# A change to a kernel

A Trainium2 kernel in raw Bass. Each change is traced through the code before it is run; then its result is given, and at the end why.

## The inputs

The reference program's inputs, by name, type and shape:

~~~text
x: float32 [3125, 256]
src: int32 [53125]
dst: int32 [53125]
edge_weight: float32 [53125]
L0_gnn_W1: float32 [256, 8, 32]
L0_gnn_a_src1: float32 [8, 32]
L0_gnn_a_dst1: float32 [8, 32]
L0_gnn_b1: float32 [256]
L0_gnn_W2: float32 [256, 1, 256]
L0_gnn_a_src2: float32 [1, 256]
L0_gnn_a_dst2: float32 [1, 256]
L0_gnn_b2: float32 [256]
L0_ffn_gate_w: float32 [256, 8]
L0_ffn_gate_b: float32 [8]
L0_ffn_W1: float32 [8, 256, 512]
L0_ffn_b1: float32 [8, 512]
L0_ffn_W2: float32 [8, 512, 256]
L0_ffn_b2: float32 [8, 256]
L1_gnn_W: float32 [256, 256]
L1_gnn_b: float32 [256]
L1_ffn_gate_w: float32 [256, 8]
L1_ffn_gate_b: float32 [8]
L1_ffn_w1: float32 [8, 256, 1024]
L1_ffn_b1: float32 [8, 1024]
L1_ffn_w2: float32 [8, 1024, 256]
L1_ffn_b2: float32 [8, 256]
~~~

## The kernel

This version passes the check below. Parts that the changes do not touch are left out, as marked.

~~~python
from contextlib import ExitStack
import numpy as np
import concourse.bass as bass
from concourse import mybir
F32 = mybir.dt.float32
BF16 = mybir.dt.bfloat16
I32 = mybir.dt.int32
U8 = mybir.dt.uint8
ALU = mybir.AluOpType
ACT = mybir.ActivationFunctionType
AX = mybir.AxisListType
P = 128
N, D = 3125, 256
NT = -(-N // P)
NP = NT * P
E = 53125
ET = 416
# ... lines 18 to 46 left out
        self.engine, self.sem, self.count = engine, sem, 0
    def link(self, instruction):
        self.count += 1
        instruction.then_inc(self.sem, 1)
        self.engine.wait_ge(self.sem, self.count)
def load_rows(sp, dst, src, count, sem):
    full = count // P
# ... lines 54 to 67 left out
class Graph:
# ... lines 69 to 71 left out
    def semaphores(self, c):
        taken = []
        def sem(name):
            number = self.numbers[self.at % len(self.numbers)]
            taken.append(self.nc.alloc_semaphore(f"{name}_{self.at}", num=number))
            self.at += 1
            return taken[-1]
        c.callback(lambda: self.nc.clear_and_free_semaphores(taken))
        return sem
def constants(nc, g, ctx):
    sb = lambda n, s, d=F32: ctx.enter_context(nc.sbuf_tensor(n, s, d, allow_name_mangling=True))
# ... lines 83 to 87 left out
    g.before = sb("before", [P, P])
    g.ones = sb("ones", [P, P])
    with ExitStack() as c:
        s_iota = g.semaphores(c)("s_iota")
        with nc.Block() as block:
            @block.gpsimd
            def _(pool):
                pool.iota(g.iota_row[:], [[1, P]], base=0, channel_multiplier=0, allow_small_or_imprecise_dtypes=True).then_inc(s_iota, 1)
                pool.iota(g.iota_col[:], [[0, 1]], base=0, channel_multiplier=1, allow_small_or_imprecise_dtypes=True).then_inc(s_iota, 1)
                pool.iota(g.iota25[:], [[1, 32]], base=0, channel_multiplier=0, allow_small_or_imprecise_dtypes=True).then_inc(s_iota, 1)
            @block.vector
            def _(dve):
                dve.memset(g.ones[:], 1.0)
                dve.wait_ge(s_iota, 3)
# ... lines 102 to 108 stand in the diff
    g.weight = sb("weight", [P, ET])
    g.is_last = sb("is_last", [P, ET])
    g.src_idx = sb("src_idx", [P, ET], I32)
    g.parts_dram = nc.dram_tensor("parts_dram", (8, EP), BF16, kind="Internal").ap()
    with ExitStack() as c:
        rows = c.enter_context(nc.sbuf_tensor("rows", [P, 4, RG, P], I32, allow_name_mangling=True))
        rows_f = c.enter_context(nc.sbuf_tensor("rows_f", [P, 4, RG, P], F32, allow_name_mangling=True))
        parts = c.enter_context(nc.sbuf_tensor("parts", [P, 4, RG, P], I32, allow_name_mangling=True))
        parts_bf = c.enter_context(nc.sbuf_tensor("parts_bf", [P, 8, RG, P], BF16, allow_name_mangling=True))
# ... lines 118 to 125 stand in the diff
            @block.sync
            def _(sp):
                sp.wait_ge(s_padded, 4)
# ... lines 129 to 146 stand in the diff
                dve.tensor_scalar(parts[:, 0:2], rows[:, 0:2], P - 1, None, ALU.bitwise_and).then_inc(s_chain, 1)
                dve.tensor_scalar(parts[:, 2:4], rows[:, 0:2], 7, None, ALU.logical_shift_right).then_inc(s_chain, 1)
                dve.wait_ge(s_chain, 2)
                dve.tensor_copy(parts_bf[:, 0:2], parts[:, 0:2]).then_inc(s_low, 1)
                dve.tensor_scalar(centred[:], parts[:, 2:4], float(NT - 1), float(-MID), ALU.min, ALU.add).then_inc(s_chain, 1)
                dve.wait_ge(s_chain, 3)
                for s in range(2):
                    dve.tensor_tensor(parts_bf[:, 2 + 3 * s], centred[:, s], centred[:, s], ALU.mult).then_inc(s_low, 1)
                dve.tensor_copy(parts_bf[:, 3:7:3], centred[:]).then_inc(s_low, 1)
                dve.memset(parts_bf[:, 4:8:3], 1.0).then_inc(s_low, 1)
                dve.wait_ge(s_turned, 1)
                dve.tensor_copy(g.src_key[:], turned[:, 0, 0:ET])
                dve.tensor_copy(g.dst_key[:], turned[:, 1, 0:ET]).then_inc(s_chain, 1)
                dve.tensor_copy(g.weight[:], turned[:, 3, 0:ET])
                dve.tensor_scalar(g.src_idx[:], turned[:, 0, 0:ET], float(N - 1), None, ALU.min)
                dve.wait_ge(s_chain, 4)
                dve.tensor_tensor(g.is_last[:], turned[:, 2, 0:ET], g.dst_key[:], ALU.not_equal)
            @block.tensor
            def _(pe):
                pe.wait_ge(s_float, 1)
                for i in range(4):
                    for r in range(RG):
                        k = min(P, ET - r * P)
                        mm = pe.transpose(turned[:, i, r * P:r * P + k], rows_f[0:k, i, r, :], g.ident[0:k, 0:k])
                mm.then_inc(s_turned, 1)
def high_parts(nc, name, g, key, ctx):
    hot = ctx.enter_context(nc.sbuf_tensor(name, [P, ET, NT], U8))
    with ExitStack() as c:
        ki = c.enter_context(nc.sbuf_tensor("ki", [P, ET], I32, allow_name_mangling=True))
        hi = c.enter_context(nc.sbuf_tensor("hi", [P, ET], F32, allow_name_mangling=True))
        s = g.semaphores(c)("s_hi")
        with nc.Block() as block:
            @block.vector
            def _(dve):
                ch = Chain(dve, s)
                ch.link(dve.tensor_copy(ki[:], key[:]))
                ch.link(dve.tensor_scalar(ki[:], ki[:], 7, None, ALU.logical_shift_right))
                ch.link(dve.tensor_copy(hi[:], ki[:]))
                dve.tensor_tensor(hot[:], hi[:].unsqueeze(2).to_broadcast([P, ET, NT]),
                                  g.iota25[:, 0:NT].unsqueeze(1).to_broadcast([P, ET, NT]), ALU.is_equal)
    return hot
# ... lines 188 to 198 stand in the diff
        past = tb("past", [VG, VQ, NT])
        prod = tb("prod", [VG, VQ, NT])
        vi = tb("vi", [VG, VQ])
# ... lines 202 to 204 left out
        total = c.enter_context(nc.psum_tensor("total", [P, NT], F32, allow_name_mangling=True))
        sem = g.semaphores(c)
        s_part, s_total, s_vi, s_chain, s_spread, s_every = map(sem, ("s_part", "s_total", "s_vi", "s_chain", "s_spread", "s_every"))
        with nc.Block() as block:
            @block.gpsimd
            def _(pool):
                pool.iota(vi[:], [[VG, VQ]], base=0, channel_multiplier=1, allow_small_or_imprecise_dtypes=True).then_inc(s_vi, 1)
            @block.tensor
            def _(pe):
                pe.wait_ge(s_part, NT)
                pe.matmul(total[:], g.ones[:], part[:], start=True, stop=True).then_inc(s_total, 1)
                pe.wait_ge(s_spread, 1)
                for i in range(2):
                    mm = pe.matmul(everywhere[:, i, 0:V], g.ones[0:VG, :], spread[:, i].rearrange("p q v -> p (q v)"), start=True, stop=True)
                mm.then_inc(s_every, 1)
            @block.vector
            def _(dve):
# ... lines 222 to 230 left out
                start, first, last, nvis, vend, off, step = (work[:, i, :] for i in range(7))
# ... lines 232 to 250 left out
                ch.link(dve.tensor_tensor(prod[:], past[:], work[0:VG, 6, :].unsqueeze(1).to_broadcast(shape), ALU.mult))
# ... lines 252 to 254 left out
                ch.link(dve.tensor_tensor(spread[:], both[:].unsqueeze(3).to_broadcast([VG, 2, VQ, VG]),
                                          g.ident[0:VG, 0:VG].unsqueeze(1).unsqueeze(1).to_broadcast([VG, 2, VQ, VG]), ALU.mult))
                dve.sem_inc(s_spread, 1)
                ch.link(dve.memset(table[:], DUMMY))
                dve.wait_ge(s_every, 1)
# ... lines 260 to 266 stand in the diff
        stats = tb("stats", [P, NT, 6])
        mv = tb("mv", [P, NT, 2])
        std = tb("std", [P, NT])
        rstd = tb("rstd", [P, NT])
        turn = [c.enter_context(nc.psum_tensor(f"turn{i}", [P, KC * P], F32, allow_name_mangling=True)) for i in range(4)]
        sem = g.semaphores(c)
        s_var, s_eps, s_std, s_norm, s_turn, s_copied, s_chain = map(
            sem, ("s_var", "s_eps", "s_std", "s_norm", "s_turn", "s_copied", "s_chain"))
# ... lines 275 to 278 left out
            def _(pool):
                send(pool)
# ... lines 281 to 313 left out
            def _(pe):
                for t in range(NT):
                    pe.wait_ge(s_norm, t + 1)
                    if t >= 4:
                        pe.wait_ge(s_copied, t - 3)
                    for k in range(KC):
                        mm = pe.transpose(turn[t % 4][:, k * P:(k + 1) * P], norm[:, t, k * P:(k + 1) * P], g.ident[:])
                    mm.then_inc(s_turn, 1)
def project(nc, g, name, turned, W, attention, heads, send_pairs, ctx):
    C = heads if attention else 0
    h = ctx.enter_context(nc.sbuf_tensor(name + "_h", [P, NT, D], F32, side="right"))
    al = ctx.enter_context(nc.sbuf_tensor(name + "_al", [P, NT, 2, max(C, 1)], F32, side="right"))
    table = nc.dram_tensor(name + "_table_dram", (NP, D), F32, kind="Internal").ap()
    al_dram = nc.dram_tensor(name + "_al_dram", (NP, C), F32, kind="Internal").ap() if C > 1 else None
    with ExitStack() as c:
        tb = lambda n, s, d=F32: c.enter_context(nc.sbuf_tensor(n, s, d, allow_name_mangling=True))
# ... lines 330 to 334 left out
        sem = g.semaphores(c)
        s_w, s_chain, s_wcat, s_mm, s_h, s_out = map(sem, ("s_w", "s_chain", "s_wcat", "s_mm", "s_h", "s_out"))
# ... lines 337 to 341 left out
            def _(pool):
                send(pool)
# ... lines 344 to 375 left out
            def _(act):
                for t in range(NT):
                    act.wait_ge(s_mm, t + 1)
                    if C:
                        act.activation(al[:, t].rearrange("p s c -> p (s c)"), ps[t % 4][:, D:], ACT.Copy).then_inc(s_h, 1)
                    act.activation(h[:, t, :], ps[t % 4][:, 0:D], ACT.Copy).then_inc(s_h, 1)
# ... lines 382 to 386 left out
    sem = g.semaphores(c)
    tb = lambda n, s, d=F32: c.enter_context(nc.sbuf_tensor(n, s, d, allow_name_mangling=True))
# ... lines 389 to 416 left out
def expand(nc, g, name, al, al_dram, heads, send_pairs, ctx):
    C = heads
    BT = 16
# ... lines 420 to 424 left out
    RING = 8 if C > 1 else 4
    ae = [ctx.enter_context(nc.sbuf_tensor(f"{name}_ae{s}", [P, ET, C], F32)) for s in range(2)]
    with ExitStack() as c:
        tb = lambda n, s, d=F32: c.enter_context(nc.sbuf_tensor(n, s, d, allow_name_mangling=True))
        rest = tb("rest", [P, 2, C, NT])
        part = [tb(f"part{j}", [P, 2, C, NT], BF16) for j in range(3)]
# ... lines 431 to 437 left out
        sem = g.semaphores(c)
        s_chain, s_parts, s_hot, s_bank, s_picked = map(sem, ("s_chain", "s_parts", "s_hot", "s_bank", "s_picked"))
# ... lines 440 to 448 left out
        with nc.Block() as block:
            @block.gpsimd
            def _(pool):
                if G:
                    with pool.Fori(0, BLOCKS // 2) as i:
                        for j in range(2):
# ... lines 455 to 457 left out
                            for u in range(G):
                                pool.indirect_dma_start(out=got[j][:, u, :], out_offset=None, in_=al_dram,
                                                        in_offset=bass.IndirectOffsetOnAxis(ap=idx_now[j][:, u:u + 1], axis=0)).then_inc(s_got[j], 16)
                send(pool)
            @block.scalar
            def _(act):
# ... lines 464 to 466 left out
                def indices(i, j):
                    act.sem_inc(s_act, 1)
                    act.activation(idx_now[j][:], g.src_idx[:, bass.ds((2 * i + j) * BT + BT - G, G)], ACT.Copy).then_inc(s_idx, 1)
                def place(i, j):
                    act.wait_ge(s_got[j], 16 * G * i + 16 * G)
                    act.sem_inc(s_act, 1)
                    act.activation(ae[0][:, bass.ds((2 * i + j) * BT + BT - G, G), :], got[j][:], ACT.Copy).then_inc(s_placed, 1)
# ... lines 474 to 481 left out
                place(BLOCKS // 2 - 1, 1)
            @block.sync
            def _(sp):
                with sp.Fori(0, BLOCKS // 2) as i:
                    for j in range(2):
                        for s in range(2):
                            sp.wait_ge(s_hot, 4 * i + (2 * j + s + 1))
                            sp.wait_ge(s_bank, 2 * NB * i + (NB * j + (NB0, NB)[s]))
                            edges = bass.ds((2 * i + j) * (BT * P), BY_PE[s] * P)
                            sp.dma_start(lo_rows[s][j][:], g.parts_dram[s:s + 1, edges].to_broadcast([P, BY_PE[s] * P])).then_inc(s_lo[s][j], 16)
                            sp.dma_start(tile_rows[s][j][:], g.parts_dram[2 + 3 * s:5 + 3 * s, edges]).then_inc(s_lo[s][j], 16)
            @block.vector
            def _(dve):
                ch = Chain(dve, s_chain)
                ch.link(dve.tensor_copy(rest[:], al[:].rearrange("p t s c -> p s c t")))
                for j in range(3):
                    ch.link(dve.tensor_copy(part[j][:], rest[:]))
                    if j < 2:
                        ch.link(dve.tensor_tensor(rest[:], rest[:], part[j][:], ALU.subtract))
                t, twice, square = quad[:, 0, :], quad[:, 1, :], quad[:, 2, :]
                ch.link(dve.tensor_scalar(row_is[:], g.iota25[0:3, 0:3], g.iota_col[0:3, 0:1], None, ALU.is_equal))
                ch.link(dve.tensor_scalar(t, g.iota25[0:3, 0:NT], float(-MID), None, ALU.add))
                ch.link(dve.tensor_tensor(square, t, t, ALU.mult))
                ch.link(dve.tensor_scalar(twice, t, row_is[:, 1:2], 2.0, ALU.mult, ALU.mult))
                ch.link(dve.tensor_scalar(square, square, row_is[:, 2:3], None, ALU.mult))
                ch.link(dve.tensor_tensor(t, twice, square, ALU.subtract))
                ch.link(dve.tensor_scalar(t, t, row_is[:, 0:1], FAR, ALU.subtract, ALU.mult))
                ch.link(dve.tensor_copy(quad_bf[:], t.unsqueeze(1).to_broadcast([3, C, NT])))
                dve.sem_inc(s_parts, 1)
                dve.sem_inc(s_hot, 4)
                dve.sem_inc(s_bank, 2 * NB)
                dve.sem_inc(s_picked, RING)
                def compare(i, j):
                    for s in range(2):
                        dve.wait_ge(s_lo[s][j], 32 * i + 32)
                        dve.wait_ge(s_bank, 2 * NB * i + (NB * j + (NB0, NB)[s]))
                        dve.tensor_scalar(hot_lo[s][j][:], lo_rows[s][j][:], g.iota_col[:, 0:1], None, ALU.is_equal).then_inc(s_hot, 1)
                def select(i, j):
                    for b in range(NB):
                        at = NB * j + b
                        dve.wait_ge(s_bank, 2 * NB * i + (at + 1 + 2 * NB))
                        dve.tensor_reduce(ae[side(b)][:, bass.ds((2 * i + j) * BT + (b - NB0 * side(b)) * TB, TB), :], ps[at % RING][:],
# ... lines 524 to 534 left out
            def _(pe):
                pe.wait_ge(s_parts, 1)
                with pe.Fori(0, BLOCKS // 2) as i:
                    for at in range(2 * NB):
                        j, b, r = at // NB, at % NB, at % RING
                        s = side(b)
                        if b in (0, NB0):
                            pe.wait_ge(s_hot, 4 * i + (2 * j + s + 5))
                        pe.wait_ge(s_picked, 2 * NB * i + (at + 1))
                        for k in range(TB):
                            tile = (b - NB0 * s) * TB + k
                            into = ps[r][:, k].rearrange("p c t -> p (c t)")
                            edges = slice(tile * P, (tile + 1) * P)
                            pe.matmul(into, tile_rows[s][j][:, edges], quad_bf[:].rearrange("p c t -> p (c t)"), start=True, stop=False)
                            for n in range(3):
                                mm = pe.matmul(into, hot_lo[s][j][:, edges], part[n][:, s].rearrange("p c t -> p (c t)"),
# ... lines 551 to 553 left out
def edge_softmax(nc, g, name, ae, dst, heads, send_pairs, ctx):
    C = heads
    R = CH * C
    ext = ctx.enter_context(nc.sbuf_tensor(name + "_ext", [P, ET, 2 * C + 2], F32, side="right"))
    with ExitStack() as c:
        tb = lambda n, s, d=F32: c.enter_context(nc.sbuf_tensor(n, s, d, allow_name_mangling=True))
# ... lines 560 to 567 left out
        ends = tb("ends_c", [R, 4])
# ... lines 569 to 572 left out
        small = c.enter_context(nc.psum_tensor("small", [P, 512], F32, allow_name_mangling=True))
        sem = g.semaphores(c)
        s_pad, s_d, s_in, s_val, s_ends, s_row, s_back_row, s_back, s_run, s_out, s_most, s_logit, s_p, s_chain = map(sem, (
# ... lines 576 to 584 left out
            def _(pool):
                send(pool)
            @block.sync
            def _(sp):
                sp.wait_ge(s_pad, 1)
                sp.dma_start(d_i[0:R - C, :], dst[0:(CH - 1) * CL].rearrange("(c n) -> c n", n=CL).unsqueeze(1).to_broadcast([CH - 1, C, CL])).then_inc(s_d, 16)
                sp.dma_start(d_i[R - C:R, 0:tail], dst[(CH - 1) * CL:E].rearrange("(o n) -> o n", o=1).to_broadcast([C, tail])).then_inc(s_d, 16)
# ... lines 592 to 686 left out
def aggregate(nc, g, name, table, idx, visits, values, heads, summed, acc):
    vt, minus = visits
    VW = values.shape[2]
    W = D + summed
    with ExitStack() as c:
        tb = lambda n, s, d=F32: c.enter_context(nc.sbuf_tensor(n, s, d, allow_name_mangling=True))
        idx_now = [tb(f"idx_now{u}", [P, 1], I32) for u in range(SLOTS)]
        rows = [tb(f"rows{u}", [P, D]) for u in range(SLOTS)]
        msg = [tb(f"msg{u}", [P, D + VW]) for u in range(SLOTS)]
        hot = [tb(f"hot{u}", [P, P]) for u in range(SLOTS)]
        ps = [c.enter_context(nc.psum_tensor(f"sum{u}", [P, W], F32, allow_name_mangling=True)) for u in range(SLOTS)]
        sem = g.semaphores(c)
        s_go, s_act, s_idx, s_values, s_msg, s_sum, s_acc, s_hot = map(sem, ("s_go", "s_act", "s_idx", "s_values", "s_msg", "s_sum", "s_acc", "s_hot"))
        s_rows = [sem(f"s_rows{u}") for u in range(SLOTS)]
# ... lines 701 to 707 left out
        with nc.Block() as block:
            @block.gpsimd
            def _(pool):
                with pool.Fori(0, ROUNDS) as i:
                    for u in range(SLOTS):
# ... lines 713 to 715 left out
                        pool.indirect_dma_start(out=rows[u][:], out_offset=None, in_=table,
                                                in_offset=bass.IndirectOffsetOnAxis(ap=idx_now[u][:], axis=0)).then_inc(s_rows[u], 16)
# ... lines 718 to 758 left out
            def _(pe):
                with pe.Fori(0, ROUNDS) as i:
                    for u in range(SLOTS):
                        pe.wait_ge(s_hot, SLOTS * i + (u + 1))
                        pe.wait_ge(s_acc, SLOTS * i + (u + LAG + 2))
                        pe.wait_ge(s_msg, SLOTS * i + (u + 1 + SLOTS))
                        pe.matmul(ps[u][:], hot[u][:], msg[u][:, 0:W], start=True, stop=True).then_inc(s_sum, 1)
def finish_attention(nc, g, acc, h, al, bias, heads, x):
    C = heads
    with ExitStack() as c:
        tb = lambda n, s, d=F32: c.enter_context(nc.sbuf_tensor(n, s, d, allow_name_mangling=True))
        b_row = tb("b_row", [P, D])
        w = tb("w_fin", [P, 7, NT, C])
        sem = g.semaphores(c)
        s_b, s_chain, s_logit, s_exp, s_coef, s_own, s_num = map(sem, ("s_b", "s_chain", "s_logit", "s_exp", "s_coef", "s_own", "s_num"))
        own, near, top, den, c_near, c_own, spare = (w[:, i] for i in range(7))
        heads_of = lambda a: a.rearrange("p t (h f) -> p t h f", h=C)
        over = lambda a: a.unsqueeze(3).to_broadcast([P, NT, C, D // C])
        sums = acc[:, 0:NT, 0:D]
        with nc.Block() as block:
            @block.sync
            def _(sp):
                sp.dma_start(b_row[:], bias.rearrange("(o d) -> o d", o=1).to_broadcast([P, D])).then_inc(s_b, 16)
# ... lines 782 to 807 left out
            def _(act):
                act.wait_ge(s_logit, 1)
                act.activation(w[:, 0:2], w[:, 0:2], ACT.Exp).then_inc(s_exp, 1)
            @block.gpsimd
            def _(pool):
                pool.wait_ge(s_coef, 1)
                pool.tensor_tensor(heads_of(h[:]), heads_of(h[:]), over(c_own), ALU.mult).then_inc(s_own, 1)
# ... lines 815 to 821 stand in the diff
        tb = lambda n, s, d=F32: c.enter_context(nc.sbuf_tensor(n, s, d, allow_name_mangling=True))
        rank = tb("rank", [P, NT, ET])
        total = tb("total", [P, NT])
        base = tb("base", [P, NT])
# ... lines 826 to 828 left out
        sem = g.semaphores(c)
        s_number, s_scan, s_total, s_base, s_chain, s_zero, s_zeroed = map(
            sem, ("s_number", "s_scan", "s_total", "s_base", "s_chain", "s_zero", "s_zeroed"))
        zeros = tb("zeros", [P, ZT, D])
        with nc.Block() as block:
            @block.sync
            def _(sp):
                sp.wait_ge(s_zero, 1)
                for r in range(0, ST, ZT):
                    sp.dma_start(zero_dram[r * P:(r + ZT) * P].rearrange("(p a) d -> p a d", p=P), zeros[:]).then_inc(s_zeroed, 16)
                sp.wait_ge(s_zeroed, 16 * (ST // ZT))
            @block.gpsimd
            def _(pool):
                pool.memset(zeros[:], 0.0).then_inc(s_zero, 1)
                pool.iota(number[:], [[P, ET]], base=0, channel_multiplier=1, allow_small_or_imprecise_dtypes=True).then_inc(s_number, 1)
            @block.tensor
            def _(pe):
                pe.wait_ge(s_total, 1)
                pe.matmul(ps[:], g.before[:], total[:], start=True, stop=True).then_inc(s_base, 1)
# ... lines 848 to 862 stand in the diff
                ch.link(dve.scalar_tensor_tensor(number[:], g.src_key[:], float(NP), number[:], ALU.is_ge, ALU.mult))
                ch.link(dve.tensor_tensor(g.spot[:], place[:], number[:], ALU.add))
def read_list(nc, g, ctx):
    sb = lambda n, s, d=F32: ctx.enter_context(nc.sbuf_tensor(n, s, d, allow_name_mangling=True))
    idx = sb("l_idx", [P, ET], I32)
    values = sb("l_values", [P, ET, 2])
    with ExitStack() as c:
        rows = c.enter_context(nc.sbuf_tensor("l_rows", [P, RG, P, 4], F32, allow_name_mangling=True))
        ps = c.enter_context(nc.psum_tensor("l_turned", [P, 3, 512], F32, allow_name_mangling=True))
        s_rows, s_turned = map(g.semaphores(c), ("s_rows", "s_turned"))
        with nc.Block() as block:
            @block.sync
            def _(sp):
                o = g.list_dram
                sp.dma_start(rows[:, 0:3], o[0:3 * P * P].rearrange("(g k e) f -> k g e f", k=P, e=P)).then_inc(s_rows, 16)
                sp.dma_start(rows[0:ET - 3 * P, 3], o[3 * P * P:EP].rearrange("(k e) f -> k e f", e=P)).then_inc(s_rows, 16)
            @block.tensor
            def _(pe):
                pe.wait_ge(s_rows, 32)
                for f in range(3):
                    for r in range(RG):
                        k = min(P, ET - r * P)
                        mm = pe.transpose(ps[:, f, r * P:r * P + k], rows[0:k, r, :, f], g.ident[0:k, 0:k])
                mm.then_inc(s_turned, 1)
            @block.vector
            def _(dve):
                dve.wait_ge(s_turned, 1)
                dve.tensor_scalar(idx[:], ps[:, 0, 0:ET], float(N - 1), None, ALU.min)
                dve.tensor_copy(values[:, :, 0], ps[:, 2, 0:ET])
                dve.tensor_copy(values[:, :, 1], ps[:, 1, 0:ET])
    return idx, values
def gate(nc, g, probs, turned, gate_w, gate_b):
    with ExitStack() as c:
        tb = lambda n, s, d=F32: c.enter_context(nc.sbuf_tensor(n, s, d, allow_name_mangling=True))
# ... lines 897 to 900 left out
        sem = g.semaphores(c)
        s_w, s_mm, s_logit, s_exp, s_chain = map(sem, ("s_w", "s_mm", "s_logit", "s_exp", "s_chain"))
# ... lines 903 to 905 left out
            def _(sp):
                sp.dma_start(w[:], gate_w.rearrange("(k p) e -> p k e", p=P)).then_inc(s_w, 16)
                sp.dma_start(b[:], gate_b.rearrange("(o e) -> o e", o=1).to_broadcast([P, EXPERTS])).then_inc(s_w, 16)
            @block.tensor
            def _(pe):
                pe.wait_ge(s_w, 32)
                for t in range(NT):
                    for k in range(KC):
                        mm = pe.matmul(ps[:, t, :], turned[:, k, t * P:(t + 1) * P], w[:, k, :], start=(k == 0), stop=(k == KC - 1))
                mm.then_inc(s_mm, 1)
            @block.scalar
            def _(act):
                act.wait_ge(s_logit, 1)
                act.activation(probs[:], probs[:], ACT.Exp).then_inc(s_exp, 1)
# ... lines 920 to 932 left out
def bias_columns(nc, g, b, parts, ctx):
    cols = ctx.enter_context(nc.sbuf_tensor("b1_cols", [P, EXPERTS, parts], F32, allow_name_mangling=True))
    with ExitStack() as c:
        rows = c.enter_context(nc.sbuf_tensor("b1_rows", [EXPERTS * parts, P], F32, allow_name_mangling=True))
        ps = c.enter_context(nc.psum_tensor("b1_ps", [P, EXPERTS * parts], F32, allow_name_mangling=True))
        s_rows, s_turned = map(g.semaphores(c), ("s_rows", "s_turned"))
        with nc.Block() as block:
            @block.sync
            def _(sp):
                sp.dma_start(rows[:], b.rearrange("e (k p) -> (e k) p", p=P)).then_inc(s_rows, 16)
            @block.tensor
            def _(pe):
                pe.wait_ge(s_rows, 16)
                pe.transpose(ps[:], rows[:], g.ident[0:EXPERTS * parts, 0:EXPERTS * parts]).then_inc(s_turned, 1)
            @block.vector
            def _(dve):
                dve.wait_ge(s_turned, 1)
                dve.tensor_copy(cols[:].rearrange("p e k -> p (e k)"), ps[:])
# ... lines 951 to 960 left out
    sb = lambda n, s, d=F32: ctx.enter_context(nc.sbuf_tensor(n, s, d, allow_name_mangling=True))
    m = Mixture()
    m.take = sb("take2", [P, 2, NT], I32)
    m.factor = sb("factor2", [P, 2, NT])
# ... lines 965 to 970 left out
        tb = lambda n, s, d=F32: c.enter_context(nc.sbuf_tensor(n, s, d, allow_name_mangling=True))
        hot = tb("hot_r2", [P, 2, NT, EXPERTS])
# ... lines 973 to 979 left out
        rank = tb("rank_r2", [P, NT, EXPERTS])
        mine = tb("mine2", [P, 2, NT, EXPERTS])
# ... lines 982 to 987 left out
        sem = g.semaphores(c)
        s_number, s_chain, s_hot, s_ranks, s_put, s_sent, s_w = map(sem, ("s_number", "s_chain", "s_hot", "s_ranks", "s_put", "s_sent", "s_w"))
# ... lines 990 to 992 left out
            def _(sp):
                sp.dma_start(m.w1[:].rearrange("p e k f -> p (e k) f"), W1.rearrange("e (k p) f -> p (e k) f", p=P)).then_inc(s_w, 16)
                sp.dma_start(m.b2[:], b2).then_inc(s_w, 16)
                sp.dma_start(m.w2[:].rearrange("p e k f -> p (e k) f"), W2.rearrange("e (k p) f -> p (e k) f", p=P)).then_inc(s_w, 16)
                sp.wait_ge(s_w, 48)
# ... lines 998 to 1008 left out
            def _(pe):
                pe.wait_ge(s_hot, 1)
                rows = both[:].rearrange("p t e -> p (t e)")
                pe.matmul(ps[:, 0, 0:NT * EXPERTS], g.before[:], rows, start=True, stop=True)
                pe.matmul(ps[:, 1, 0:NT * EXPERTS], g.ones[:], rows, start=True, stop=True).then_inc(s_ranks, 1)
# ... lines 1014 to 1066 left out
        tb = lambda n, s, d=F32: c.enter_context(nc.sbuf_tensor(n, s, d, allow_name_mangling=True))
# ... lines 1068 to 1079 left out
        sem = g.semaphores(c)
# ... lines 1081 to 1094 left out
            def _(pool):
                send(pool)
            @block.sync
            def _(sp):
                with sp.Fori(0, ST // U) as i:
                    for u in range(U):
                        sp.wait_ge(s_turn, U * i + (u + 1))
                        sp.dma_start(xin[u % RING_X][:], rows_dram[bass.ds((U * i + u) * P, P)]).then_inc(s_xin[u % RING_X], 16)
# ... lines 1103 to 1184 left out
    RING = 8
    with ExitStack() as c:
        tb = lambda n, s, d=F32: c.enter_context(nc.sbuf_tensor(n, s, d, allow_name_mangling=True))
        rows = [tb(f"rows_m{u}", [P, D]) for u in range(RING)]
        cw_turned = tb("cw_turned", [EXPERTS, NT, P])
        ps = [c.enter_context(nc.psum_tensor(f"ps_b{j}", [P, 512], F32, allow_name_mangling=True)) for j in range(4)]
        sem = g.semaphores(c)
        s_turn, s_turned, s_bias, s_bias_in, s_used = map(sem, ("s_turn", "s_turned", "s_bias", "s_bias_in", "s_used"))
        s_rows = [sem(f"s_rows{u}") for u in range(RING)]
# ... lines 1194 to 1197 left out
            def _(pool):
                for n, (i, tile) in enumerate(order):
                    if n >= RING:
                        pool.wait_ge(s_used, n - RING + 1)
                    pool.indirect_dma_start(out=rows[n % RING][:], out_offset=None, in_=y_dram,
                                            in_offset=bass.IndirectOffsetOnAxis(ap=m.take[:, i, tile:tile + 1], axis=0)
                                            ).then_inc(s_rows[n % RING], 16)
# ... lines 1205 to 1218 left out
            def _(act):
                for q in range(TG):
                    n = min(NT, 4 * q + 4) - 4 * q
                    act.wait_ge(s_turn, q + 1)
                    act.activation(cw_turned[:, 4 * q:4 * q + n, :].rearrange("e t n -> e (t n)"), ps[q % 4][0:EXPERTS, 0:n * P], ACT.Copy).then_inc(s_turned, 1)
# ... lines 1224 to 1241 left out
            def _(sp):
                sp.dma_start(b_row[:], bias.rearrange("(o d) -> o d", o=1).to_broadcast([P, D])).then_inc(s_b, 16)
            @block.gpsimd
            def _(pool):
                pool.wait_ge(s_b, 16)
                pool.tensor_tensor(acc[:, 0:NT, :], acc[:, 0:NT, :], b_row[:].unsqueeze(1).to_broadcast([P, NT, D]), ALU.add).then_inc(s_sum, 1)
            @block.vector
            def _(dve):
                dve.wait_ge(s_sum, 1)
                dve.tensor_tensor(x[:], x[:], acc[:, 0:NT, :], ALU.add)
def route(nc, g, probs, xn, rows_dram, weights, ctx):
    sb = lambda n, s, d=F32: ctx.enter_context(nc.sbuf_tensor(n, s, d, allow_name_mangling=True))
    take = sb("take", [P, NT], I32)
    factor = sb("factor", [P, NT])
    with ExitStack() as c:
        tb = lambda n, s, d=F32: c.enter_context(nc.sbuf_tensor(n, s, d, allow_name_mangling=True))
        hot = tb("hot_r", [P, NT, EXPERTS])
# ... lines 1259 to 1261 left out
        rank = tb("rank_r", [P, NT, EXPERTS])
        put = tb("put", [P, NT], I32)
        ps = c.enter_context(nc.psum_tensor("route_ps", [P, 2, 512], F32, allow_name_mangling=True))
        sem = g.semaphores(c)
        s_number, s_chain, s_hot, s_ranks, s_put, s_sent = map(sem, ("s_number", "s_chain", "s_hot", "s_ranks", "s_put", "s_sent"))
# ... lines 1267 to 1270 left out
            def _(sp):
                for j in range(2):
                    weights.load(sp, j, j)
            @block.gpsimd
            def _(pool):
                pool.iota(number, [[P, NT]], base=0, channel_multiplier=1, allow_small_or_imprecise_dtypes=True).then_inc(s_number, 1)
                pool.wait_ge(s_put, 1)
                for t in range(NT):
                    pool.indirect_dma_start(out=rows_dram, out_offset=bass.IndirectOffsetOnAxis(ap=put[:, t:t + 1], axis=0),
                                            in_=xn[:, t, :], in_offset=None).then_inc(s_sent, 16)
                pool.wait_ge(s_sent, 16 * NT)
            @block.tensor
            def _(pe):
                pe.wait_ge(s_hot, 1)
                rows = hot[:].rearrange("p t e -> p (t e)")
                pe.matmul(ps[:, 0, 0:NT * EXPERTS], g.before[:], rows, start=True, stop=True)
                pe.matmul(ps[:, 1, 0:NT * EXPERTS], g.ones[:], rows, start=True, stop=True).then_inc(s_ranks, 1)
# ... lines 1288 to 1322 left out
        tb = lambda n, s: ctx.enter_context(nc.sbuf_tensor(n, s, F32, allow_name_mangling=True))
# ... lines 1324 to 1327 left out
        sem = g.semaphores(ctx)
# ... lines 1329 to 1333 left out
def expert_layers(nc, g, weights, rows_dram, y_dram, b1):
    FC = F2 // P
    RT = CAPP // P
    with ExitStack() as c:
        tb = lambda n, s, d=F32: c.enter_context(nc.sbuf_tensor(n, s, d, allow_name_mangling=True))
# ... lines 1339 to 1347 left out
        sem = g.semaphores(c)
        s_act, s_turn, s_turned, s_up, s_hid, s_y, s_out_y = map(sem, ("s_act", "s_turn", "s_turned", "s_up", "s_hid", "s_y", "s_out_y"))
# ... lines 1350 to 1352 left out
        with nc.Block() as block:
            @block.sync
            def _(sp):
                def rows(i, j):
# ... lines 1357 to 1420 left out
            def _(dve):
# ... lines 1422 to 1425 left out
                def rows(i, j):
                    dve.wait_ge(s_y, 2 * RT * i + RT * (j + 1))
                    for k in range(KC):
                        dve.wait_ge(s_turn, 2 * KC * i + (KC * (j + 2) + k + 1))
                        dve.tensor_copy(xt[j][:, k, :], ps_t[k][:]).then_inc(s_turned, 1)
# ... lines 1431 to 1435 left out
                rows(0, 0)
                with dve.Fori(0, PAIRS - 1) as i:
                    rows(i, 1)
                    output(i, 0)
                    rows(i + 1, 0)
                    output(i, 1)
                rows(PAIRS - 1, 1)
# ... lines 1443 to 1503 stand in the diff
    with ExitStack() as left:
        turned = left.enter_context(nc.sbuf_tensor(name + "_turned", [P, KC, NP], F32))
        if turned_from == "norm":
            with nc.sbuf_tensor(name + "_xn", [P, NT, D], F32) as xn:
# ... lines 1508 to 1510 left out
        if turned_from != "norm":
            ctx.close()
        h, al, table, al_dram = project(nc, g, name, turned, W, (a_src, a_dst), C, pairs[1], ctx)
# ... lines 1514 to 1516 left out
    acc = ctx.enter_context(nc.sbuf_tensor(name + "_acc", [P, NT + 1, D + 2 * C + 1], F32, side="right"))
    aggregate(nc, g, name, table, g.src_idx, visits, ext, C, 2 * C + 1, acc)
    finish_attention(nc, g, acc, h, al, bias, C, x_out)
    return acc
def build(nc, x, src, dst, edge_weight, L0_gnn_W1, L0_gnn_a_src1, L0_gnn_a_dst1, L0_gnn_b1, L0_gnn_W2, L0_gnn_a_src2,
          L0_gnn_a_dst2, L0_gnn_b2, L0_ffn_gate_w, L0_ffn_gate_b, L0_ffn_W1, L0_ffn_b1, L0_ffn_W2, L0_ffn_b2, L1_gnn_W,
          L1_gnn_b, L1_ffn_gate_w, L1_ffn_gate_b, L1_ffn_w1, L1_ffn_b1, L1_ffn_w2, L1_ffn_b2, out, stop=99, probe=None):
    g = Graph(nc)
    rows_dram = nc.dram_tensor("rows_dram", (ST * P + NP + P, D), F32, kind="Internal").ap()
    y_dram = nc.dram_tensor("y_dram", (ST * P, D), F32, kind="Internal").ap()
# ... lines 1527 to 1547 stand in the diff
            xn = left.enter_context(nc.sbuf_tensor("ffn0_xn", [P, NT, D], F32))
            probs = left.enter_context(nc.sbuf_tensor("ffn0_probs", [P, NT, EXPERTS], F32))
            with nc.sbuf_tensor("ffn0_turned", [P, KC, NP], F32) as turned:
                normalise(nc, g, xs, xn, turned)
                gate(nc, g, probs, turned, L0_ffn_gate_w, L0_ffn_gate_b)
            with ExitStack() as inner:
                mix = route_top2(nc, g, probs, xn, rows_dram, L0_ffn_W1, L0_ffn_W2, L0_ffn_b2, inner)
                expert_tiles(nc, g, mix, rows_dram, y_dram, L0_ffn_b1, ET // (2 * GROUP) - g.sent)
                combine_top2(nc, g, xs, mix, y_dram)
        if stop == 3:
            probe(nc, xs[:]); return
        with ExitStack() as left:
            l_idx, l_values = read_list(nc, g, left)
            with ExitStack() as right:
                with ExitStack() as inner:
                    turned = inner.enter_context(nc.sbuf_tensor("gcn_turned", [P, KC, NP], F32))
                    with nc.sbuf_tensor("gcn_xn", [P, NT, D], F32) as xn:
                        normalise(nc, g, xs, xn, turned)
                    _, _, table, _ = project(nc, g, "gcn", turned, L1_gnn_W, None, 1, 0, right)
# ... lines 1567 to 1571 left out
        with ExitStack() as left:
            xn = left.enter_context(nc.sbuf_tensor("ffn1_xn", [P, NT, D], F32))
            probs = left.enter_context(nc.sbuf_tensor("ffn1_probs", [P, NT, EXPERTS], F32))
            with nc.sbuf_tensor("ffn1_turned", [P, KC, NP], F32) as turned:
# ... lines 1576 to 1578 left out
            take, factor = route(nc, g, probs, xn, rows_dram, weights, left)
# ... lines 1580 to 1602 left out
~~~

## The check

Each version is built for the chip and then run in the instruction-level simulator with its race detector on. The run must end, and the outputs must be finite and agree with the reference within bounds. A version can fail by a data race, a semaphore race, a deadlock, NaN or inf, wrong values, a read of memory that it has not written, or a refusal by the build. The simulator fills memory that was never written with NaN and refuses most reads of bytes that still belong to an earlier tile.

## Change 1, to the kernel above

~~~diff
--- before.py
+++ after.py
@@ -102,7 +102,7 @@
                 dve.tensor_scalar(g.falling[:], g.iota25[:, 0:EXPERTS], -1.0, float(EXPERTS), ALU.mult, ALU.add)
                 dve.tensor_scalar(g.ident[:], g.iota_row[:], g.iota_col[:, 0:1], None, ALU.is_equal)
                 dve.tensor_scalar(g.before[:], g.iota_row[:], g.iota_col[:, 0:1], None, ALU.is_gt)
-def graph_tables(nc, g, src, dst, w, ctx):
+def graph_tables(nc, g, src, dst, w, x_dram, x, ctx):
     sb = lambda n, s, d=F32: ctx.enter_context(nc.sbuf_tensor(n, s, d, allow_name_mangling=True))
     g.src_key = sb("src_key", [P, ET])
     g.dst_key = sb("dst_key", [P, ET])
@@ -118,8 +118,8 @@
         centred = c.enter_context(nc.sbuf_tensor("centred", [P, 2, RG, P], F32, allow_name_mangling=True))
         turned = c.enter_context(nc.psum_tensor("turned", [P, 4, 512], F32, allow_name_mangling=True))
         sem = g.semaphores(c)
-        s_padded, s_rows, s_float, s_turned, s_low, s_out, s_chain = map(
-            sem, ("s_padded", "s_rows", "s_float", "s_turned", "s_low", "s_out", "s_chain"))
+        s_padded, s_rows, s_float, s_turned, s_low, s_out, s_chain, s_x, s_x_pad = map(
+            sem, ("s_padded", "s_rows", "s_float", "s_turned", "s_low", "s_out", "s_chain", "s_x", "s_x_pad"))
         loads = [0]
         lists = ((src, E), (dst, E), (dst[1:E], E - 1), (w, E))
         with nc.Block() as block:
@@ -129,18 +129,24 @@
                 for i, (a, count) in enumerate(lists):
                     into = rows[:, i] if i < 3 else rows_f[:, 3]
                     loads[0] += load_rows(sp, into, a, count, s_rows)
+                full = (NT - 1) * P
+                sp.dma_start(x[:, 0:NT - 1, :], x_dram[0:full].rearrange("(t p) d -> p t d", p=P)).then_inc(s_x, 16)
+                sp.wait_ge(s_x_pad, 1)
+                sp.dma_start(x[0:N - full, NT - 1, :], x_dram[full:N]).then_inc(s_x, 16)
                 sp.wait_ge(s_low, 5)
                 for q in range(8):
                     o = g.parts_dram[q]
                     sp.dma_start(o[0:3 * P * P].rearrange("(g k e) -> k g e", k=P, e=P), parts_bf[:, q, 0:3, :]).then_inc(s_out, 16)
                     sp.dma_start(o[3 * P * P:EP].rearrange("(k e) -> k e", e=P), parts_bf[0:ET - 3 * P, q, 3, :]).then_inc(s_out, 16)
                 sp.wait_ge(s_out, 16 * 16)
+                sp.wait_ge(s_x, 32)
             @block.vector
             def _(dve):
                 dve.memset(rows[:, 0], PAD_KEY).then_inc(s_padded, 1)
                 dve.memset(rows[:, 1], PAD_KEY).then_inc(s_padded, 1)
                 dve.memset(rows[:, 2], PAD_KEY + 1).then_inc(s_padded, 1)
                 dve.memset(rows_f[:, 3], 0.0).then_inc(s_padded, 1)
+                dve.memset(x[:, NT - 1, :], 0.0).then_inc(s_x_pad, 1)
                 dve.wait_ge(s_padded, 4)
                 dve.wait_ge(s_rows, 16 * loads[0])
                 dve.tensor_copy(rows_f[:, 0:3], rows[:, 0:3]).then_inc(s_float, 1)
@@ -188,11 +194,11 @@
 def visit_tables(nc, name, g, key, ctx):
     sb = lambda n, s, d=F32: ctx.enter_context(nc.sbuf_tensor(n, s, d, allow_name_mangling=True))
     table = sb(name + "_table", [1, 2, V + SLOTS], I32)
+    part = sb(name + "_part", [P, NT])
     minus = sb(name + "_minus", [P, V])
     ends = sb(name + "_ends", [P, NT])
     with ExitStack() as c:
         tb = lambda n, s, d=F32: c.enter_context(nc.sbuf_tensor(n, s, d, allow_name_mangling=True))
-        part = tb("part", [P, NT])
         junk = tb("junk", [P, 2, ET], BF16)
         work = tb("work", [P, 8, NT])
         work_i = tb("work_i", [P, 2, NT], I32)
@@ -260,7 +266,7 @@
                 dve.tensor_scalar(table[:, 0, 0:V], everywhere[0:1, 1, 0:V], float(ET - 1), None, ALU.min)
                 dve.tensor_copy(table[:, 1, LAG:LAG + V], everywhere[0:1, 0, 0:V])
                 dve.tensor_scalar(minus[:], everywhere[:, 0, 0:V], -float(P), None, ALU.mult)
-    return table, minus, ends
+    return table, minus, ends, part
 def normalise(nc, g, x, out, turned_out, send_pairs=0):
     with ExitStack() as c:
         tb = lambda n, s, d=F32: c.enter_context(nc.sbuf_tensor(n, s, d, allow_name_mangling=True))
@@ -815,7 +821,7 @@
                 pool.wait_ge(s_own, 1)
                 pool.wait_ge(s_b, 16)
                 pool.tensor_tensor(h[:], h[:], b_row[:].unsqueeze(1).to_broadcast([P, NT, D]), ALU.add).then_inc(s_own, 1)
-def by_source(nc, g, hot, ends, zero_dram):
+def by_source(nc, g, hot, ends, part, zero_dram):
     ZT = 8
     g.list_dram = nc.dram_tensor("list_dram", (EP, 4), F32, kind="Internal").ap()
     with ExitStack() as c:
@@ -848,15 +854,16 @@
             @block.vector
             def _(dve):
                 ch = Chain(dve, s_chain)
-                for t in range(NT):
-                    dve.tensor_tensor_scan(rank[:, t, :], g.ones[:, 0:1].to_broadcast([P, ET]), hot[:, :, t], 0.0,
-                                           ALU.mult, ALU.add).then_inc(s_scan, 1)
-                dve.wait_ge(s_scan, NT)
-                dve.tensor_copy(total[:], rank[:, :, ET - 1]).then_inc(s_total, 1)
+                dve.tensor_copy(total[:, 0:1], part[:, 0:1])
+                ch.link(dve.tensor_tensor(total[:, 1:NT], part[:, 1:NT], part[:, 0:NT - 1], ALU.subtract))
+                dve.sem_inc(s_total, 1)
                 dve.wait_ge(s_base, 1)
                 ch.link(dve.tensor_scalar(base[:], ps[:], -1.0, None, ALU.add))
                 ch.link(dve.tensor_tensor(base[:, 1:NT], base[:, 1:NT], ends[:, 0:NT - 1], ALU.add))
-                ch.link(dve.tensor_tensor(rank[:], rank[:], base[:].unsqueeze(2).to_broadcast([P, NT, ET]), ALU.add))
+                for t in range(NT):
+                    dve.tensor_tensor_scan(rank[:, t, :], g.ones[:, 0:1].to_broadcast([P, ET]), hot[:, :, t], base[:, t:t + 1],
+                                           ALU.mult, ALU.add).then_inc(s_scan, 1)
+                dve.wait_ge(s_scan, NT)
                 ch.link(dve.tensor_tensor(rank[:], rank[:], hot[:].rearrange("p k t -> p t k"), ALU.mult))
                 ch.link(dve.tensor_reduce(place[:], rank[:].rearrange("p t k -> p k t"), AX.X, ALU.add))
                 dve.wait_ge(s_number, 1)
@@ -1443,61 +1450,59 @@
                 output(PAIRS - 1, 0)
                 output(PAIRS - 1, 1)
 def combine(nc, g, x, y_dram, take, factor, out):
-    RING = 8
+    BT = 5
     TOP = 3.4028234e38
     with ExitStack() as c:
         tb = lambda n, s, d=F32: c.enter_context(nc.sbuf_tensor(n, s, d, allow_name_mangling=True))
-        rows = [tb(f"rows_c{u}", [P, D]) for u in range(RING)]
-        odd = [tb(f"odd{u}", [P, 3, D], U8) for u in range(2)]
-        fill = tb("fill", [P, 3, D])
+        rows = [tb(f"rows_c{j}", [P, BT, D]) for j in range(2)]
+        add = [tb(f"add_c{j}", [P, BT, D]) for j in range(2)]
+        over = tb("over", [P, BT, D])
+        finite = tb("finite", [P, BT, D], U8)
         sem = g.semaphores(c)
-        s_fill, s_chain, s_x, s_out = map(sem, ("s_fill", "s_chain", "s_x", "s_out"))
-        s_rows = [sem(f"s_rows{u}") for u in range(RING)]
+        s_scaled, s_chain, s_added, s_out = map(sem, ("s_scaled", "s_chain", "s_added", "s_out"))
+        s_rows = [sem("s_rows0"), sem("s_rows1")]
         with nc.Block() as block:
             @block.gpsimd
             def _(pool):
                 for t in range(NT):
-                    if t >= RING:
-                        pool.wait_ge(s_x, t - RING + 1)
-                    pool.indirect_dma_start(out=rows[t % RING][:], out_offset=None, in_=y_dram,
-                                            in_offset=bass.IndirectOffsetOnAxis(ap=take[:, t:t + 1], axis=0)).then_inc(s_rows[t % RING], 16)
+                    b = t // BT
+                    if t % BT == 0 and b >= 2:
+                        pool.wait_ge(s_added, b - 1)
+                    pool.indirect_dma_start(out=rows[b % 2][:, t % BT, :], out_offset=None, in_=y_dram,
+                                            in_offset=bass.IndirectOffsetOnAxis(ap=take[:, t:t + 1], axis=0)).then_inc(s_rows[b % 2], 16)
+            @block.scalar
+            def _(act):
+                for t in range(NT):
+                    b, r = t // BT, rows[t // BT % 2][:, t % BT, :]
+                    if t % BT == 0:
+                        act.wait_ge(s_rows[b % 2], 16 * BT * (b // 2 + 1))
+                    act.activation(r, r, ACT.Copy, scale=factor[:, t:t + 1]).then_inc(s_scaled, 1)
             @block.vector
             def _(dve):
                 ch = Chain(dve, s_chain)
-                for i, v in enumerate((0.0, 1e4, -1e4)):
-                    dve.memset(fill[:, i, :], v).then_inc(s_fill, 1)
-                dve.wait_ge(s_fill, 3)
-                for t in range(NT):
-                    r, m = rows[t % RING], odd[t % 2]
-                    dve.wait_ge(s_rows[t % RING], 16 * (t // RING + 1))
-                    ch.link(dve.tensor_scalar(r[:], r[:], factor[:, t:t + 1], None, ALU.mult))
-                    dve.tensor_tensor(m[:, 0], r[:], r[:], ALU.not_equal)
-                    dve.tensor_scalar(m[:, 1], r[:], TOP, None, ALU.is_gt)
-                    ch.link(dve.tensor_scalar(m[:, 2], r[:], -TOP, None, ALU.is_lt))
-                    for i in range(3):
-                        ch.link(dve.copy_predicated(r[:], m[:, i], fill[:, i, :]))
-                    dve.tensor_tensor(x[:, t, :], x[:, t, :], r[:], ALU.add).then_inc(s_x, 1)
+                for b in range(NT // BT):
+                    r, a, mine = rows[b % 2], add[b % 2], x[:, b * BT:(b + 1) * BT, :]
+                    if b >= 2:
+                        dve.wait_ge(s_out, 16 * (b - 1))
+                    dve.wait_ge(s_scaled, BT * (b + 1))
+                    dve.tensor_scalar(finite[:], r[:], 0.0, 0.0, ALU.mult, ALU.is_equal)
+                    ch.link(dve.tensor_scalar(over[:], r[:], TOP, None, ALU.is_gt))
+                    ch.link(dve.scalar_tensor_tensor(over[:], r[:], -TOP, over[:], ALU.is_lt, ALU.subtract))
+                    dve.scalar_tensor_tensor(a[:], over[:], -1e4, mine, ALU.mult, ALU.add)
+                    ch.link(dve.tensor_tensor(r[:], r[:], mine, ALU.add))
+                    ch.link(dve.copy_predicated(a[:], finite[:], r[:]))
+                    dve.sem_inc(s_added, 1)
             @block.sync
             def _(sp):
-                for t in range(NT):
-                    n = min(P, N - t * P)
-                    sp.wait_ge(s_x, t + 1)
-                    sp.dma_start(out[t * P:t * P + n], x[0:n, t, :]).then_inc(s_out, 16)
-                sp.wait_ge(s_out, 16 * NT)
-def load_nodes(nc, g, x, x_dram):
-    with ExitStack() as c:
-        s_pad, s_x = map(g.semaphores(c), ("s_pad", "s_x"))
-        with nc.Block() as block:
-            @block.vector
-            def _(dve):
-                dve.memset(x[:, NT - 1, :], 0.0).then_inc(s_pad, 1)
-            @block.sync
-            def _(sp):
-                full = (NT - 1) * P
-                sp.dma_start(x[:, 0:NT - 1, :], x_dram[0:full].rearrange("(t p) d -> p t d", p=P)).then_inc(s_x, 16)
-                sp.wait_ge(s_pad, 1)
-                sp.dma_start(x[0:N - full, NT - 1, :], x_dram[full:N]).then_inc(s_x, 16)
-                sp.wait_ge(s_x, 32)
+                for b in range(NT // BT):
+                    sp.wait_ge(s_added, b + 1)
+                    last = b == NT // BT - 1
+                    n = BT - 1 if last else BT
+                    r = b * BT * P
+                    sp.dma_start(out[r:r + n * P].rearrange("(t p) d -> p t d", p=P), add[b % 2][:, 0:n, :]).then_inc(s_out, 16)
+                    if last:
+                        sp.dma_start(out[r + n * P:N], add[b % 2][0:N - r - n * P, n, :]).then_inc(s_out, 16)
+                sp.wait_ge(s_out, 16 * (NT // BT + 1))
 def attention_layer(nc, g, name, turned_from, x_in, weights, heads, dst, visits, x_out, pairs, ctx):
     W, a_src, a_dst, bias = weights
     C = heads
@@ -1527,21 +1532,20 @@
     with ExitStack() as keep:
         constants(nc, g, keep)
         xs = keep.enter_context(nc.sbuf_tensor("x_nodes", [P, NT, D], F32))
-        load_nodes(nc, g, xs, x)
-        graph_tables(nc, g, src, dst, edge_weight, keep)
-        to_dst, minus_dst, _ = visit_tables(nc, "by_dst", g, g.dst_key, keep)
-        to_src, minus_src, ends = visit_tables(nc, "by_src", g, g.src_key, keep)
+        graph_tables(nc, g, src, dst, edge_weight, x, xs, keep)
+        to_dst, minus_dst, _, _ = visit_tables(nc, "by_dst", g, g.dst_key, keep)
+        to_src, minus_src, ends, part = visit_tables(nc, "by_src", g, g.src_key, keep)
         g.spot = keep.enter_context(nc.sbuf_tensor("spot", [P, ET], I32))
         with ExitStack() as before:
             hot_src = high_parts(nc, "hot_src", g, g.src_key, before)
-            by_source(nc, g, hot_src, ends, rows_dram)
+            by_source(nc, g, hot_src, ends, part, rows_dram)
         with ExitStack() as right:
             acc = attention_layer(nc, g, "gat1", "norm", xs, (L0_gnn_W1, L0_gnn_a_src1, L0_gnn_a_dst1, L0_gnn_b1), HEADS,
-                                  dst, (to_dst, minus_dst), None, (2, 1, 1, 3), right)
+                                  dst, (to_dst, minus_dst), None, (1, 1, 1, 2), right)
             if stop == 1:
                 probe(nc, acc[:, 0:NT, 0:D]); return
             attention_layer(nc, g, "gat2", "sums", acc[:, 0:NT, 0:D], (L0_gnn_W2, L0_gnn_a_src2, L0_gnn_a_dst2, L0_gnn_b2), 1,
-                            dst, (to_dst, minus_dst), xs, (1, 1, 4, 2), right)
+                            dst, (to_dst, minus_dst), xs, (0, 1, 5, 2), right)
         if stop == 2:
             probe(nc, xs[:]); return
         with ExitStack() as left:
~~~

### Trace

1. Diff, in order.
- `graph_tables` gains `x_dram, x`, semaphores `s_x`, `s_x_pad`, two loads of `x` on sync, and a memset of `x[:, NT - 1, :]` on vector. `load_nodes` goes.
- `visit_tables`: `part` [P, NT] moves from `c` to `ctx` under a new name and is returned.
- `by_source`: `total` comes from differences of `part`. The scans move after `base` and start from `base[:, t:t + 1]`.
- `combine`: batches of `BT = 5` tiles, `rows` and `add` with two slots each, `over`, `finite`, a new scalar-engine stage, semaphores `s_scaled`, `s_added`, `s_out`, `s_rows` x 2.
- `build`: call sites change, and pair counts go from (2,1,1,3), (1,1,4,2) to (1,1,1,2), (0,1,5,2).

2. `graph_tables`, sync side. Could sync and vector wait on each other? Sync waits `s_padded` 4, issues loads, then `sp.wait_ge(s_x_pad, 1)`. The vector memset of `x` stands before `dve.wait_ge(s_padded, 4)` and has no wait in front of it, so it always runs. Vector's `s_rows` wait needs only loads issued before that point. There is no cycle.

3. Does the load of `x` overlap the memset? The first DMA writes tiles 0 to 23 and the memset tile 24. The second DMA writes `x[0:53, 24, :]` (3125 - 3072 = 53) after `s_x_pad`. The only wait on `s_x` is 32, the full total of two DMAs, so no partial count is used. The block ends after it, and `normalise` reads `xs` later.

4. `part` moved. It adds 100 data bytes per partition kept through the build, a small growth. The matmul `pe.matmul(total[:], g.ones[:], part[:], ...)` still names it. Its writers, counted by `s_part`, are in lines left out. The difference formula needs `part[:, t]` to be a running count of keys up to tile t. The name `ends` and the later `start, first, last` work fit that, but the deciding lines are not printed.

5. `by_source` ordering. `dve.tensor_copy(total[:, 0:1], ...)` carries no increment, and the next instruction is linked. They write disjoint columns. ScalarE and VectorE queues are strict FIFO by the Trainium skill's PSUM page, and the linked instruction's count comes after the copy on that engine. Then `dve.sem_inc(s_total, 1)` releases the matmul, after the chain wait has passed. The result is ordered.

6. Scan with an initial operand. `base` is written by two linked instructions, so each scan reads settled values. The initial value is a [P, 1] fp32 operand beside tensor inputs in the same partitions. The old result was a scan from 0 plus `base`. The new one starts at `base`, with 1*state + hot, which is the same integer. `dve.wait_ge(s_scan, NT)` = 25 stands before `rank * hot`. Values match.

7. `combine`, gathers. For b = 0 and 1 there is no wait. At t = 10 (b = 2) pool waits `s_added` 1, at b = 3 it waits 2, at b = 4 it waits 3. Slot 0 is released by batch 0's `s_added`, and batch 0's last read of `rows[0]` is the linked `copy_predicated`. `s_rows0` receives 80 per batch. Scalar waits 80, 160, 240 for b = 0, 2, 4. Batch 2's gathers are issued only after `s_added` 1, which follows scalar's wait for 80, so no mixing of batches occurs there.

8. Scaling. Each `act.activation(r, r, ACT.Copy, scale=factor[:, t:t + 1])` increments `s_scaled`. Vector waits 5, 10, 15, 20, 25. Only one in-order engine increments, so each count names its instructions.

9. Non-finite handling. For +inf: `over` = 1, then 0 - 1 = -1, times -1e4 gives +1e4. For -inf: 1 - 0 = 1 gives -1e4. For NaN both compares are false, so `a` = `mine`. Finite elements get `finite` = 1 and take `r + mine`. This agrees with the old fills 0, 1e4, -1e4. `finite` and `a` are unlinked, but each is followed by linked instructions on the same engine before a reader.

10. Output DMAs. b = 0 to 3 send 5 full tiles each. b = 4 starts at row 2560, sends 4 tiles up to 3072, then 53 rows. That is six DMAs, and the final wait is 16 * 6 = 96. The counts agree.

11. Reuse of `add`. Vector, for b >= 2, runs `dve.wait_ge(s_out, 16 * (b - 1))` before writing `add[b % 2]`. At b = 2 the wait is 16. Which DMAs may have been issued by then? Vector has already done `sem_inc(s_added, 1)` for b = 0 and b = 1. Sync waits only `s_added` 1 and then 2, and nothing makes it wait for DMA 0 to finish before it issues DMA 1. Both raise the one semaphore `s_out`.

12. Can the value 16 come from both? The DMA page of the Trainium skill says that each of up to 16 engines posts its own +1 independently, that completion is not FIFO per issuing engine, and that two DMAs in flight on one semaphore can fill a lower count. So 16 may be, say, 10 from DMA 0 and 6 from DMA 1 while DMA 0 still reads `add[0]`. Nothing else orders vector's write: pool and scalar wait on `s_added` and `s_rows`, never on the stores.

13. The same at b = 3 and b = 4. The wait for 32 can be met with DMA 2 in flight, and 48 with DMA 3 in flight. The removed `combine` had no such intermediate wait: its only `s_out` wait was the total, 16 * NT. Elsewhere each in-flight slot has its own semaphore, as in `s_lo[s][j]` and `s_rows{u}`.

14. Pair counts. The first layer sends 5 instead of 7, the second 8 as before, and `expert_tiles` takes `ET // (2 * GROUP) - g.sent`, which absorbs the two. The `send` code and the users of each pair are left out. Space in `combine` rises from about 12.5 to 26.9 KB per partition. The total alive there cannot be formed.

15. Weighing. The riskiest access is vector's write to `add[b % 2]` from b = 2 on, guarded by a wait that increments of two different DMAs can meet. It follows from printed lines on every schedule in which store 0 has not finished before store 1 is issued, and no line excludes that. The overwrite of `add[0]` during a read is its consequence. The unseen lines on `part` and `send` remain a lesser doubt. The forecast is a semaphore race on `s_out` in `combine`.

Verdict before the run: it fails with a semaphore race (chance of passing: 12 in 100).

### Result

The version failed with a semaphore race.

~~~text
SemaphoreRace: DVE (I-10626) waits for semaphore $248 s_out_304 >= 16, which can be met by SP (I-10667) (incremented it to 16) and also by SP (I-10669) (incremented it to 32): on hardware the wait may pass after either.
~~~

## Trying a fix

Steps 11 and 12 found it. DVE (I-10626) is the wait at b = 2 for s_out_304 >= 16. SP (I-10667) and SP (I-10669) are the stores of batches 0 and 1. Each slot of `add` needs its own store semaphore, which also mends the waits of step 13.

~~~diff
--- before.py
+++ after.py
@@ -1460,5 +1460,6 @@
         finite = tb("finite", [P, BT, D], U8)
         sem = g.semaphores(c)
-        s_scaled, s_chain, s_added, s_out = map(sem, ("s_scaled", "s_chain", "s_added", "s_out"))
+        s_scaled, s_chain, s_added = map(sem, ("s_scaled", "s_chain", "s_added"))
+        s_out = [sem("s_out0"), sem("s_out1")]
         s_rows = [sem("s_rows0"), sem("s_rows1")]
         with nc.Block() as block:
@@ -1484,5 +1485,5 @@
                     r, a, mine = rows[b % 2], add[b % 2], x[:, b * BT:(b + 1) * BT, :]
                     if b >= 2:
-                        dve.wait_ge(s_out, 16 * (b - 1))
+                        dve.wait_ge(s_out[b % 2], 16 * (b // 2))
                     dve.wait_ge(s_scaled, BT * (b + 1))
                     dve.tensor_scalar(finite[:], r[:], 0.0, 0.0, ALU.mult, ALU.is_equal)
@@ -1500,8 +1501,9 @@
                     n = BT - 1 if last else BT
                     r = b * BT * P
-                    sp.dma_start(out[r:r + n * P].rearrange("(t p) d -> p t d", p=P), add[b % 2][:, 0:n, :]).then_inc(s_out, 16)
+                    sp.dma_start(out[r:r + n * P].rearrange("(t p) d -> p t d", p=P), add[b % 2][:, 0:n, :]).then_inc(s_out[b % 2], 16)
                     if last:
-                        sp.dma_start(out[r + n * P:N], add[b % 2][0:N - r - n * P, n, :]).then_inc(s_out, 16)
-                sp.wait_ge(s_out, 16 * (NT // BT + 1))
+                        sp.dma_start(out[r + n * P:N], add[b % 2][0:N - r - n * P, n, :]).then_inc(s_out[b % 2], 16)
+                sp.wait_ge(s_out[0], 16 * (NT // BT // 2 + 2))
+                sp.wait_ge(s_out[1], 16 * (NT // BT // 2))
 def attention_layer(nc, g, name, turned_from, x_in, weights, heads, dst, visits, x_out, pairs, ctx):
     W, a_src, a_dst, bias = weights
~~~

Vector waits for 16 on slot 0, 16 on slot 1 and 32 on slot 0 at b = 2, 3 and 4. The next store of a slot is issued only after the `s_added` that follows that wait, so no later increment can meet it. Slot 0 receives four stores and slot 1 two, which match the final waits of 64 and 32. One more semaphore is taken, fewer than the old `combine` took. The unprinted `part` and `send` lines could still hide a fault. Chance of passing: 88 in 100.

The patched version passed the check.

The patched version passed, though it was not run on a chip. The run confirms that a semaphore for each slot cures the fault. The waits at b = 3 and b = 4 were patched together with the one at b = 2, so no run tested them alone. Batching, scaling and the overlap of two stores remain, and no order is added beyond the reuse of a slot. No printed line shows another place to mend.

## Why change 1 failed

The rule is in the Trainium skill's DMA page: engines post +1 independently, and two DMAs sharing a semaphore can fill a lower count. Before the change each store read its own tile of `x`, which `combine` did not write again, so no intermediate count was needed. On a chip vector could overwrite `add[0]` while store 0 still reads it, so wrong rows could reach `out`; not run.

The trace in hindsight. The forecast was right; steps 11 and 12 decided it.

Step 4 is short in its count: `visit_tables` is called twice with `keep`, so the moved `part` tensors add 200 data bytes per partition, not 100. Step 14 mixes units: 12,800 bytes is 12.5 KiB, but 26,880 bytes is 26.25 KiB. Neither slip touches the forecast.

Steps 4 and 14 left doubts about `part` and `send`, which rest on left-out lines. The patched version keeps both as the change made them and passed, so neither fails this check. The waits for 32 and 48 in step 13 have the same flaw, though the message does not name them, and the patched version mends them too.

To carry over. When a wait for an intermediate count of a DMA semaphore guards the reuse of a slot, check whether another DMA on that same semaphore can be in flight before the wait passes and before the counted DMAs have finished; if so the count does not show which DMA finished. An increment ordered after the wait, or after the counted increments, is safe.
